# A change to a kernel

A Trainium2 kernel in raw Bass. Each change is traced through the code before it is run; then its result is given, and at the end why.

## The inputs

From the reference program:

~~~python
kernel_name = 'mk_cond_resid_d2_seqx_r8_4d8286'
_drawn_inputs = setup_inputs
def setup_inputs(seed: int=0):
    np.random.seed(seed)
    _w = jnp.asarray
    def _rec_inputs():
        import jax
        import jax.numpy as jnp
        _rk = jax.random.key(seed)
        x = -0.000125 + 0.9999 * jax.random.normal(jax.random.fold_in(_rk, 1), (64, 32, 512), jnp.float32)
        _lenS = 32 - jax.random.randint(jax.random.fold_in(_rk, 7), (64,), 0, max(1, 32 // 4) + 1, jnp.int32)
        _lenS2 = 32 - jax.random.randint(jax.random.fold_in(_rk, 8), (64,), 0, max(1, 32 // 4) + 1, jnp.int32)
        itok_B_3_7 = jax.random.randint(jax.random.fold_in(_rk, 11), (64,), 3, 8, jnp.int32)
        itok_B_0_15 = jax.random.randint(jax.random.fold_in(_rk, 12), (64,), 0, 16, jnp.int32)
        return (x, itok_B_3_7, itok_B_0_15)
    x, itok_B_3_7, itok_B_0_15 = _rec_inputs()
    def _L0_cond_setup():
        import jax, jax.numpy as jnp
        import numpy as np
        MAX_LORAS, OUT, IN = (8, 512, 512)
        B, S = (4, 256)
        key = jax.random.key(seed)
        k1, k2, k3 = jax.random.split(key, 3)
        x = jax.random.normal(k1, (B, S, IN), dtype=jnp.float32)
        weight = jax.random.normal(k2, (MAX_LORAS, OUT, IN), dtype=jnp.float32) * 0.02
        adapter_ids = jax.random.randint(k3, (B,), 0, MAX_LORAS, dtype=jnp.int32)
        return {'x': x, 'weight': weight, 'adapter_ids': adapter_ids}
    _L0_cond_all = _L0_cond_setup()
    _L0_cond_in = {k: v for k, v in _L0_cond_all.items() if k in ('weight',)}
    del _L0_cond_all
    def _L1_cond_setup():
        import jax, jax.numpy as jnp
        import numpy as np
        B, C, T = (64, 32, 512)
        S, D = (16, 32)
        key = jax.random.key(seed)
        k1, k2, k3 = jax.random.split(key, 3)
        x = jax.random.normal(k1, (B, C, T), dtype=jnp.float32)
        condition = jax.random.randint(k2, (B,), 0, S, dtype=jnp.int64)
        bound = float(np.sqrt(6.0 / C))
        weights = jax.random.uniform(k3, (S, C, D), dtype=jnp.float32, minval=-bound, maxval=bound)
        return {'x': x, 'condition': condition, 'weights': weights}
    _L1_cond_all = _L1_cond_setup()
    _L1_cond_in = {k: v for k, v in _L1_cond_all.items() if k in ('weights',)}
    del _L1_cond_all
    return {'x': x, 'itok_B_3_7': itok_B_3_7, 'itok_B_0_15': itok_B_0_15, 'L0_cond_weight': _L0_cond_in['weight'], 'L1_cond_weights': _L1_cond_in['weights']}
def setup_inputs(seed=0):
    import zlib
    import numpy as np
    out = dict(_drawn_inputs(seed))
    spreads = {}
    factors = {}
    for name, (base, spread) in spreads.items():
        noise = np.random.default_rng([zlib.crc32(name.encode()), seed]).standard_normal(out[name].shape)
        drawn = base * np.exp(spread * noise) if base else spread * noise
        out[name] = jnp.asarray(drawn.astype(out[name].dtype))
    for name, factor in factors.items():
        out[name] = (out[name] * factor).astype(out[name].dtype)
    return out
~~~

## The kernel

This version passes the check below. Lines that stand in the diff are not repeated here, as marked.

~~~python
from contextlib import ExitStack
import concourse.bass as bass
import numpy as np
from concourse import mybir
F32 = mybir.dt.float32
BF16 = mybir.dt.bfloat16
F32R = mybir.dt.float32r
I32 = mybir.dt.int32
ALU = mybir.AluOpType
AX = mybir.AxisListType
ENG = mybir.EngineType
P = 128
BATCH, CH, STEPS = 64, 32, 512
ADAPTERS, CONDS = 8, 16
ROWS = BATCH * CH
SLOTS = P // CH
CHUNKS = STEPS // P
NAT = BATCH // SLOTS
MIN_TILES = BATCH // SLOTS
MAX_TILES = (BATCH + ADAPTERS * (SLOTS - 1)) // SLOTS
ALL_SLOTS = MAX_TILES * SLOTS
U_COLS = ROWS + (SLOTS - 1) * CH
U_BANKS = 4
# ... lines 24 to 37 stand in the diff
H_ADAPTER = H_SLOT + ALL_SLOTS
H_ROW = H_ADAPTER + 1
H_BATCH = H_ROW + 1
H_END = H_BATCH + 1
T_EYE = 0
# ... lines 43 to 49 stand in the diff
        def ps(name, shape):
            return ctx.enter_context(nc.psum_tensor(name, shape, F32))
        def sem(name):
            return ctx.enter_context(nc.semaphore(name))
        x_all = sb("x_all", [P, NAT, STEPS])
        blocks = sb("blocks", [P, NAT, P])
        u_raw = sb("u_raw", [P, CHUNKS, U_COLS])
        u_hi = sb("u_hi", [P, U_RING, STEPS], F32R)
        u_lo = sb("u_lo", [P, U_RING, STEPS], F32R)
        w_raw = sb("w_raw", [P, W_RING, CHUNKS * STEPS])
        w_hi = sb("w_hi", [P, W_RING, CHUNKS * STEPS], F32R)
        w_lo = sb("w_lo", [P, W_RING, CHUNKS * STEPS], F32R)
        z_tile = sb("z_tile", [P, Z_RING, STEPS])
        head_sb = sb("head_sb", [BATCH, H_END], I32)
        eye_sb = sb("eye_sb", [P, P])
        tab_sb = sb("tab_sb", [P, T_END])
        zeros = sb("zeros", [P, STEPS], BF16)
        act_dummy = sb("act_dummy", [1, 1])
        ones_sq = sb("ones_sq", [BATCH, BATCH])
        ones_bf = sb("ones_bf", [BATCH, BATCH], BF16)
        col_32 = sb("col_32", [BATCH, 1], BF16)
        key_own = sb("key_own", [BATCH, 1])
        key_all = sb("key_all", [BATCH, BATCH])
        before = sb("before", [BATCH, BATCH], BF16)
        n_later = sb("n_later", [BATCH, 1])
        pos = sb("pos", [BATCH, 1])
        pos_row = sb("pos_row", [1, BATCH], I32)
        onehot = sb("onehot", [BATCH, ADAPTERS], BF16)
        below = sb("below", [BATCH, ADAPTERS])
        tiles = sb("tiles", [BATCH, ADAPTERS], I32)
        present = sb("present", [BATCH, ADAPTERS])
        pads = sb("pads", [BATCH, ADAPTERS])
        terms = sb("terms", [BATCH, 3, ADAPTERS])
        n_pads = sb("n_pads", [BATCH, 1])
        n_below = sb("n_below", [BATCH, 1])
        place = sb("place", [BATCH, 1])
        id_own = sb("id_own", [BATCH, 1])
        in_slot = sb("in_slot", [BATCH, ALL_SLOTS], BF16)
        at_place = sb("at_place", [BATCH, ADAPTERS], BF16)
        cols = sb("cols", [BATCH, 4], BF16)
        spare = sb("spare", [1, ALL_SLOTS])
        bases = sb("bases", [1, ALL_SLOTS])
        out_row = sb("out_row", [1, ALL_SLOTS], I32)
        meta = sb("meta", [1, MAX_TILES, M_WIDTH], I32)
        risen = sb("risen", [1, MAX_TILES])
        used = sb("used", [1, ADAPTERS], I32)
        totals = sb("totals", [1, 2], I32)
        u_ps = [ps(f"u_ps{i}", [P, STEPS]) for i in range(U_BANKS)]
        z_ps = [ps(f"z_ps{i}", [P, STEPS]) for i in range(2)]
# ... lines 99 to 105 stand in the diff
        weight_landed = [sem(f"weight_landed{k}") for k in range(ADAPTERS)]
# ... lines 107 to 115 stand in the diff
        before_ready = sem("before_ready")
        pos_ps_ready = sem("pos_ps_ready")
        pos_ready = sem("pos_ready")
        onehot_ready = sem("onehot_ready")
        counts_ready = sem("counts_ready")
        cols_ready = sem("cols_ready")
        rows_ready = sem("rows_ready")
        used_ready = sem("used_ready")
        meta_ready = sem("meta_ready")
        u_ready = sem("u_ready")
        act_moved = sem("act_moved")
        dve_moved = sem("dve_moved")
        raw_end_zeroed = sem("raw_end_zeroed")
        eye_added = sem("eye_added")
        w_hi_ready = sem("w_hi_ready")
        w_split = sem("w_split")
        u_hi_ready = sem("u_hi_ready")
        u_split = sem("u_split")
        z_ready = sem("z_ready")
        z_copied = sem("z_copied")
        z_stored = [sem(f"z_stored{i}") for i in range(Z_RING)]
        ended = sem("ended")
        def head_f(start, width=1, rows=BATCH):
# ... lines 139 to 147 stand in the diff
            return eng.value_load(totals[0:1, at:at + 1], min_val=least, max_val=largest)
        def new_place(eng, t):
            return eng.value_load(meta[0:1, t - 1, M_NEXT:M_NEXT + 1], min_val=0, max_val=ADAPTERS - 1)
        def chunk(c):
            return slice(c * STEPS, (c + 1) * STEPS)
        def chunk_of(parts, k, c):
            return parts[:, k, chunk(c)] if isinstance(k, int) else parts[:, bass.ds(k % W_RING, 1), chunk(c)].squeeze(1)
        def by_chunk(ap):
            return ap.rearrange("p (c m) -> p c m", m=P)
        def conds(n, which):
            return fours(which, head_sb[:, H_COND:H_COND + BATCH], SLOTS * n, CONDS - 1)
        def diagonal_of(n, engine, which, cond=None, slots=range(SLOTS)):
            cond = cond or conds(n, which)
            for j in slots:
                rows = slice(j * CH, (j + 1) * CH)
                weights = tab_sb[rows, T_W1:T_END].rearrange("p (s d) -> p s d", d=CH)
                last = engine.tensor_tensor(blocks[rows, n, rows], weights[:, bass.ds(cond[j], 1), :].squeeze(1),
                                            tab_sb[rows, T_EYE:T_EYE + CH], ALU.add)
# ... lines 166 to 173 stand in the diff
        @prog.sync
        def _(sp):
            sp.dma_start(head_sb[:], head).then_inc(head_landed, 16)
            def load_x(n):
                sp.dma_start(x_all[:, n, :], x[n * P:(n + 1) * P, :]).then_inc(x_landed[n], 16)
            def load_w(k):
                which = sp.value_load(used[0:1, k:k + 1], min_val=0, max_val=ADAPTERS - 1)
                for h in range(2):
                    half = slice(h * CHUNKS // 2 * STEPS, (h + 1) * CHUNKS // 2 * STEPS)
                    sp.dma_start(w_raw[:, k, half],
# ... lines 184 to 202 stand in the diff
                    load_w(k)
                    if k + 1 < W_RING:
                        load_from(k + 1)
                    sp.sem_inc(ended, 1)
            load_from(1)
            sp.wait_ge(meta_ready, 1)
            n_tiles = total(sp, 0, MIN_TILES, MAX_TILES)
            def store(t):
                to = fours(ENG.SP, out_row, SLOTS * t, (BATCH + ALL_SLOTS - 1) * CH)
                sp.wait_ge(z_copied, t + 1)
                for j in range(SLOTS if t + 1 < MIN_TILES else SLOTS // 2):
                    sp.dma_start(out[bass.ds(to[j], CH), :],
                                 z_tile[j * CH:(j + 1) * CH, t % Z_RING, :]).then_inc(z_stored[t % Z_RING], 16)
            def stored(last):
                for buf in range(Z_RING):
                    sp.wait_ge(z_stored[buf], 16 * SLOTS * ((last - buf) // Z_RING + 1))
            def store_from(t):
                store(t)
                if t + 1 == MAX_TILES:
                    stored(t)
                    return
                with sp.If(n_tiles > t + 1):
                    store_from(t + 1)
                with sp.Else():
                    stored(t)
            for t in range(MIN_TILES - 1):
                store(t)
            store_from(MIN_TILES - 1)
        @prog.gpsimd
        def _(pool):
            nc.gpsimd.memset(ones_sq[:], 1.0)
            nc.gpsimd.memset(ones_bf[:], 1.0)
            nc.gpsimd.memset(col_32[:], float(CH)).then_inc(ones_set, 1)
            for q in range(4):
                nc.gpsimd.memset(blocks[:, q * NAT // 4:(q + 1) * NAT // 4, :], 0.0).then_inc(blocks_zeroed, 1)
            def block(n):
                diagonal_of(n, nc.gpsimd, ENG.Pool).then_inc(pool_block, 1)
            half = range(SLOTS // 2)
            def diagonal(k, first, last):
                squares = w_raw[:, k % W_RING, :].rearrange("p (m c) -> p m c", c=P)
                return squares[:, first * (CHUNKS + 1):(last - 1) * (CHUNKS + 1) + 1:CHUNKS + 1, :]
            def add_eye(k, first=0, last=CHUNKS):
                ident = eye_sb[:].unsqueeze(1).broadcast_to([P, last - first, P])
                at = diagonal(k, first, last)
                nc.gpsimd.tensor_tensor(at, at, ident, ALU.add).then_inc(eye_added, 1)
            def add_eyes(k):
                for c in range(CHUNKS):
                    add_eye(k, c, c + 1)
            pool.wait_ge(head_landed, 16)
            cond = conds(0, ENG.Pool)
# ... lines 253 to 279 stand in the diff
                            pool.dma_start(w_raw[:, k % W_RING, half],
                                           w0[bass.ds(which, 1), :, half].rearrange("a p n -> p (a n)")
                                           ).then_inc(weight_landed[k], 16)
                    pool.wait_ge(weight_landed[k], 32)
                    add_eyes(k)
                    if k + 1 < ADAPTERS:
                        weights_from(k + 1)
                    pool.sem_inc(ended, 1)
            weights_from(1)
            pool.sem_inc(ended, 1)
        @prog.scalar
# ... lines 291 to 296 stand in the diff
                at = fours(ENG.Activation, pos_row, SLOTS * n, ROWS - CH)
                act.wait_ge(u_ready, n + 1)
                for j in range(SLOTS):
                    last = nc.scalar.copy(u_raw[:, :, bass.ds(at[j], CH)],
                                          by_chunk(u_ps[n % U_BANKS][:])[:, :, j * CH:(j + 1) * CH])
                last.then_inc(act_moved, 1)
# ... lines 303 to 338 stand in the diff
                out_of_psum(n)
# ... lines 340 to 364 stand in the diff
            v = nc.vector
            marked = [0]
            def mark(ins):
                marked[0] += 1
                ins.then_inc(table_step, 1)
                return marked[0]
            def after(step):
                dve.wait_ge(table_step, step)
# ... lines 373 to 378 stand in the diff
            mark(v.tensor_scalar(key_own[:], head_i(H_ADAPTER), float(BATCH), head_f(H_ROW), ALU.mult, ALU.add))
            keyed = mark(v.scalar_tensor_tensor(key_all[:], head_i(H_ALL, BATCH), float(BATCH), head_f(H_SLOT, BATCH),
                                                ALU.mult, ALU.add))
            after(keyed)
            dve.wait_ge(ones_set, 1)
            v.scalar_tensor_tensor(before[:], key_all[:], key_own[:], ones_sq[:], ALU.is_gt, ALU.mult,
                                   accum_out=n_later[:]).then_inc(before_ready, 1)
            adapter_no = head_f(H_SLOT, ADAPTERS)
            mark(v.tensor_copy(id_own[:], head_i(H_ADAPTER)))
            identified = mark(v.tensor_copy(cols[:, 2:3], head_f(H_BATCH)))
            after(identified)
            v.tensor_scalar(onehot[:], adapter_no, id_own[:], None, ALU.is_equal).then_inc(onehot_ready, 1)
            dve.wait_ge(pos_ps_ready, 1)
            v.tensor_copy(pos_row[:], z_ps[0][0:1, 0:BATCH]).then_inc(pos_ready, 1)
            mark(v.tensor_scalar(below[:], adapter_no, id_own[:], None, ALU.is_lt))
# ... lines 394 to 399 stand in the diff
            seen = mark(v.tensor_scalar(present[:], counts, 0.0, None, ALU.is_gt))
            after(tiled)
            padded = mark(v.scalar_tensor_tensor(pads[:], tiles[:], float(SLOTS), counts, ALU.mult, ALU.subtract))
            mark(v.scalar_tensor_tensor(terms[:, 0, :], counts, 1.0, below[:], ALU.mult, ALU.mult,
                                        accum_out=n_below[:]))
            after(seen)
            mark(v.scalar_tensor_tensor(terms[:, 1, :], present[:], 1.0, below[:], ALU.mult, ALU.mult,
                                        accum_out=place[:]))
# ... lines 408 to 416 stand in the diff
            mark(v.tensor_scalar(cols[:, 0:1], pos[:], float(CH), None, ALU.mult))
            mark(v.tensor_copy(cols[:, 1:2], place[:]))
            done = mark(v.tensor_scalar(cols[:, 3:4], pos[:], n_below[:], id_own[:], ALU.is_equal, ALU.mult))
            after(done)
            with nc.allow_low_precision(reason="small whole numbers"):
                v.tensor_reduce(totals[:, 0:1], tiles[0:1, :], AX.X, ALU.add).then_inc(cols_ready, 1)
                mark(v.tensor_reduce(totals[:, 1:2], present[0:1, :], AX.X, ALU.add))
            def out_of_psum(n):
                at = fours(ENG.DVE, pos_row, SLOTS * n, ROWS - CH)
                dve.wait_ge(u_ready, n + 1)
                for j in range(SLOTS):
                    last = v.tensor_copy(u_raw[:, :, bass.ds(at[j], CH)],
                                         by_chunk(u_ps[n % U_BANKS][:])[:, :, j * CH:(j + 1) * CH])
                last.then_inc(dve_moved, 1)
            def chunk_lo(k, c):
                v.tensor_tensor(chunk_of(w_lo, k, c), chunk_of(w_raw, k, c),
                                chunk_of(w_hi, k, c).bitcast(F32), ALU.subtract).then_inc(w_split, 1)
            def row(t):
                start, _, following, _ = fours(ENG.DVE, meta[:].rearrange("o t m -> o (t m)"), M_WIDTH * t, ROWS - CH)
                return start, nc.s_assert_within(following, 0, ADAPTERS - 1)
            def lo_of(k):
                with dve.If(k > 0):
                    for c in range(CHUNKS):
                        dve.wait_ge(w_hi_ready, k * CHUNKS + (c + 1))
                        chunk_lo(k, c)
            def split(t, start):
                if t >= U_RING:
                    dve.wait_ge(z_ready, t - U_RING + 1)
                raw = u_raw[:, :, bass.ds(start, P)]
                v.tensor_copy(by_chunk(u_hi[:, t % U_RING, :]), raw).then_inc(u_hi_ready, 1)
                dve.wait_ge(u_hi_ready, t + 1)
# ... lines 448 to 453 stand in the diff
            filled = mark(v.tensor_copy(meta[:, :, M_START:M_START + 2].rearrange("o t v -> o v t"),
                                        rows_ps[0:1, 0:2 * MAX_TILES].rearrange("o (v t) -> o v t", v=2)))
            spared = mark(v.scalar_tensor_tensor(spare[:], slots_ps[0:1, 0:ALL_SLOTS], 0.0,
                                                 head_f(H_SLOT, ALL_SLOTS, 1), ALU.is_equal, ALU.mult))
            based = mark(v.tensor_scalar(bases[:], slots_ps[0:1, 0:ALL_SLOTS], float(ROWS), None, ALU.add))
            after(filled)
            rose = mark(v.tensor_tensor(risen[:, 1:], meta[:, 1:, M_PLACE], meta[:, :MAX_TILES - 1, M_PLACE], ALU.is_gt))
            after(based)
            mark(v.scalar_tensor_tensor(out_row[:], spare[:], float(CH), bases[:], ALU.mult, ALU.add))
            after(rose)
# ... lines 464 to 505 stand in the diff
        def _(pe):
            pe.wait_ge(zeros_set, 1)
            def warm(times):
                for _ in range(times):
                    nc.tensor.matmul(u_ps[U_BANKS - 1][:], zeros[:, 0:P], zeros[:])
            warm(WARM_UP)
            pe.wait_ge(ones_set, 1)
            pe.wait_ge(before_ready, 1)
            nc.tensor.matmul(z_ps[0][0:1, 0:BATCH], col_32[:], before[:]).then_inc(pos_ps_ready, 1)
            def mix(n):
                pe.wait_ge(x_landed[n], 16)
                if n in BY_DVE:
                    pe.wait_ge(dve_block, BY_DVE.index(n) + 1)
                if n in BY_POOL:
# ... lines 520 to 532 stand in the diff
            def rows():
                pe.wait_ge(cols_ready, 1)
                firsts = in_slot[:].rearrange("b (t j) -> b j t", j=SLOTS)[:, 0, :]
                for i in range(2):
                    nc.tensor.matmul(rows_ps[0:1, i * MAX_TILES:(i + 1) * MAX_TILES], cols[:, i:i + 1], firsts)
                nc.tensor.matmul(slots_ps[0:1, 0:ALL_SLOTS], cols[:, 2:3], in_slot[:])
                nc.tensor.matmul(rows_ps[0:1, 64:64 + ADAPTERS], cols[:, 3:4], at_place[:]).then_inc(rows_ready, 1)
            def product(t):
                if t == 0:
# ... lines 542 to 565 stand in the diff
                if t + 1 == MAX_TILES:
                    return
                with pe.If(n_tiles > t + 1):
                    product_from(t + 1)
# ... lines 570 to 583 stand in the diff
            pe.sem_inc(ended, 1)
def kernel(x, itok_B_3_7, itok_B_0_15, L0_cond_weight, L1_cond_weights):
    import concourse.bacc as bacc
    from concourse.bass_utils import run_bass_kernel_spmd
    x = np.ascontiguousarray(x)
    id0, id1 = np.asarray(itok_B_3_7), np.asarray(itok_B_0_15)
    batch = np.arange(BATCH, dtype=np.float32)
    head = np.zeros((BATCH, H_END), np.int32)
    head[:, H_ALL:H_ALL + BATCH], head[:, H_COND:H_COND + BATCH], head[:, H_ADAPTER] = id0, id1, id0
    head[:, H_SLOT:H_SLOT + ALL_SLOTS] = np.arange(ALL_SLOTS, dtype=np.float32).view(np.int32)
    head[:, H_ROW] = batch.view(np.int32)
    head[:, H_BATCH] = (CH * (batch - BATCH)).view(np.int32)
    tab = np.zeros((P, T_END), np.float32)
    tab[:, T_EYE:T_EYE + CH] = np.tile(np.eye(CH), (SLOTS, 1))
    w1 = np.asarray(L1_cond_weights).transpose(1, 0, 2).reshape(CH, CONDS * CH)
    tab[:, T_W1:T_END] = np.tile(w1, (SLOTS, 1))
    w0 = np.asarray(L0_cond_weight).transpose(0, 2, 1).reshape(ADAPTERS, CHUNKS, P, STEPS).transpose(0, 2, 1, 3)
# ... lines 601 to 607 stand in the diff
    nc = bacc.Bacc("TRN2", target_bir_lowering=False, num_devices=1)
    args = {n: nc.dram_tensor(n, a.shape, mybir.dt.from_np(a.dtype), kind="ExternalInput").ap()
            for n, a in arrays.items()}
    out = nc.dram_tensor("out", (ROWS + ALL_SLOTS * CH, STEPS), F32, kind="ExternalOutput").ap()
    build(nc, out=out, **args)
    done = run_bass_kernel_spmd(nc, [arrays], core_ids=[0])
    return done.results[0]["out"][:ROWS].reshape(BATCH, CH, STEPS)
~~~

## The check

Each version is built for the chip and then run in the instruction-level simulator with its race detector on. The run must end, and the outputs must be finite and agree with the reference within bounds. A version can fail by a data race, a semaphore race, a deadlock, NaN or inf, wrong values, a read of memory that it has not written, or a refusal by the build. The simulator fills memory that was never written with NaN and refuses most reads of bytes that still belong to an earlier tile.

## Change 1, to the kernel above

~~~diff
--- before.py
+++ after.py
@@ -24,14 +24,14 @@
 W_RING = 4
 U_RING = 3
 Z_RING = 8
-WARM_UP, AFTER_COUNTS, AT_END = 6, 4, 2
-LAST = NAT - 1
-TO_DVE = (11, 13, 14)
-TO_ACT = tuple(n for n in range(LAST) if n not in TO_DVE)
-BY_POOL = (0, 1, 3, 4, 6, 9, 11, 13)
+WARM_UP, AFTER_COUNTS = 6, 3
+PAIR = (NAT - 2, NAT - 1)
+TO_DVE = (11, 13)
+TO_ACT = tuple(n for n in range(PAIR[0]) if n not in TO_DVE)
+BY_POOL = (0, 1, 2, 4, 6, 9, 11, 13, 15)
 BY_DVE = (0,) + tuple(n for n in range(NAT) if n not in BY_POOL)
-POOL_FIRST = 8
-HI_AFTER = {8: 1, 10: 3, 12: 4}
+HI_AFTER = {9: 1, 10: 2, 12: 3}
+LO_BY_DVE = 1
 H_ALL = 0
 H_COND = H_ALL + BATCH
 H_SLOT = H_COND + BATCH
@@ -43,7 +43,7 @@
 T_W1 = T_EYE + CH
 T_END = T_W1 + CONDS * CH
 M_START, M_PLACE, M_NEXT, M_WIDTH = 0, 1, 2, 4
-def build(nc, x, head, eye, tab, w0, out):
+def build(nc, x, head, tab, w0, out):
     with ExitStack() as ctx:
         def sb(name, shape, dt=F32):
             return ctx.enter_context(nc.sbuf_tensor(name, shape, dt))
@@ -99,7 +99,8 @@
         rows_ps = ps("rows_ps", [P, STEPS])
         slots_ps = ps("slots_ps", [P, STEPS])
         head_landed = sem("head_landed")
-        eye_landed = sem("eye_landed")
+        eye_zeroed = sem("eye_zeroed")
+        eye_made = sem("eye_made")
         tab_landed = sem("tab_landed")
         x_landed = [sem(f"x_landed{n}") for n in range(NAT)]
         chunk_landed = [sem(f"chunk_landed{c}") for c in range(CHUNKS)]
@@ -107,9 +108,11 @@
         blocks_zeroed = sem("blocks_zeroed")
         pool_block = sem("pool_block")
         dve_block = sem("dve_block")
-        u_chunk_ready = sem("u_chunk_ready")
-        chunk_moved = sem("chunk_moved")
+        pair_ready = sem("pair_ready")
+        act_half_moved = sem("act_half_moved")
+        dve_half_moved = sem("dve_half_moved")
         u_hi_chunk = sem("u_hi_chunk")
+        first_lo = sem("first_lo")
         zeros_set = sem("zeros_set")
         ones_set = sem("ones_set")
         table_step = sem("table_step")
@@ -139,9 +142,9 @@
             return head_sb[0:rows, start:start + width].bitcast(F32)
         def head_i(start, width=1, rows=BATCH):
             return head_sb[0:rows, start:start + width]
-        def fours(engine, row, at, largest):
+        def fours(engine, row, at, largest, count=SLOTS):
             _, values = nc.values_load_multi_w_load_instructions(
-                row[0:1, at:at + SLOTS], engines=[engine], min_val=0, max_val=largest,
+                row[0:1, at:at + count], engines=[engine], min_val=0, max_val=largest,
                 skip_runtime_bounds_check_because="made on the chip from counts of the 64 batches")
             return values
         def total(eng, at, least, largest):
@@ -166,8 +169,10 @@
             return last
         def halves(h):
             return slice(h * CHUNKS // 2, (h + 1) * CHUNKS // 2)
-        def last_bank(c):
-            return (u_ps[LAST % U_BANKS], slots_ps, z_ps[1], z_ps[1])[c]
+        def pair_bank(i, h):
+            return ((slots_ps, rows_ps), (u_ps[PAIR[0] % U_BANKS], u_ps[PAIR[1] % U_BANKS]))[h][i]
+        def pair_at(which):
+            return fours(which, pos_row, SLOTS * PAIR[0], ROWS - CH, 2 * SLOTS)
         def moved_before(n):
             return (TO_ACT if n in TO_ACT else TO_DVE).index(n) + 1
         prog = ctx.enter_context(nc.Block())
@@ -184,19 +189,21 @@
                                  w0[bass.ds(which, 1), :, half].rearrange("a p n -> p (a n)")
                                  ).then_inc(weight_landed[k], 16)
             sp.dma_start(tab_sb[:], tab).then_inc(tab_landed, 16)
-            for n in range(6):
-                load_x(n)
-            sp.dma_start(eye_sb[:], eye).then_inc(eye_landed, 16)
-            for n in range(6, 13):
+            for n in range(13):
                 load_x(n)
             sp.wait_ge(used_ready, 1)
             which = sp.value_load(used[0:1, 0:1], min_val=0, max_val=ADAPTERS - 1)
-            for c in range(CHUNKS):
+            def load_chunk(c):
                 sp.dma_start(w_raw[:, 0, chunk(c)],
                              w0[bass.ds(which, 1), :, chunk(c)].rearrange("a p n -> p (a n)")
                              ).then_inc(chunk_landed[c], 16)
-            for n in range(13, NAT):
-                load_x(n)
+            load_chunk(0)
+            load_chunk(1)
+            load_x(13)
+            load_chunk(2)
+            load_x(14)
+            load_x(15)
+            load_chunk(3)
             n_used = total(sp, 1, 1, ADAPTERS)
             def load_from(k):
                 with sp.If(n_used > k):
@@ -253,27 +260,31 @@
             pool.wait_ge(blocks_zeroed, 4)
             pool.wait_ge(tab_landed, 16)
             diagonal_of(0, nc.gpsimd, ENG.Pool, cond, half).then_inc(pool_block, 1)
-            for n in BY_POOL[1:POOL_FIRST]:
+            for n in BY_POOL[1:]:
                 block(n)
-            pool.wait_ge(eye_landed, 16)
-            pool.wait_ge(pool_block, POOL_FIRST)
-            for c in range(CHUNKS):
+            def eye_first(c):
                 pool.wait_ge(chunk_landed[c], 16)
                 add_eye(0, c, c + 1)
-            pool.wait_ge(eye_added, CHUNKS)
-            for n in BY_POOL[POOL_FIRST:]:
-                block(n)
-            for c in range(CHUNKS):
+            def lo_first(c):
                 pool.wait_ge(w_hi_ready, c + 1)
                 nc.gpsimd.tensor_tensor(chunk_of(w_lo, 0, c), chunk_of(w_raw, 0, c),
                                         chunk_of(w_hi, 0, c).bitcast(F32), ALU.subtract).then_inc(w_split, 1)
+            pool.wait_ge(eye_made, 1)
+            pool.wait_ge(pool_block, len(BY_POOL))
+            eye_first(0)
+            eye_first(1)
+            lo_first(0)
+            eye_first(2)
+            eye_first(3)
+            lo_first(2)
+            lo_first(3)
             pool.wait_ge(meta_ready, 1)
-            pool.wait_ge(pool_block, len(BY_POOL))
             n_used = total(pool, 1, 1, ADAPTERS)
             def weights_from(k):
                 with pool.If(n_used > k):
                     if k >= W_RING:
-                        pool.wait_ge(w_split, CHUNKS * (k - W_RING + 1))
+                        pool.wait_ge(w_split, CHUNKS * (k - W_RING + 1) - 1)
+                        pool.wait_ge(first_lo, 1)
                         which = pool.value_load(used[0:1, k:k + 1], min_val=0, max_val=ADAPTERS - 1)
                         for h in range(2):
                             half = slice(h * CHUNKS // 2 * STEPS, (h + 1) * CHUNKS // 2 * STEPS)
@@ -291,6 +302,12 @@
         def _(act):
             act.wait_ge(zeros_set, 1)
             nc.scalar.copy(act_dummy[:], zeros[0:1, 0:1])
+            act.wait_ge(eye_zeroed, 1)
+            act.wait_ge(tab_landed, 16)
+            for j in range(SLOTS):
+                rows = slice(j * CH, (j + 1) * CH)
+                last = nc.scalar.copy(eye_sb[rows, rows], tab_sb[rows, T_EYE:T_EYE + CH])
+            last.then_inc(eye_made, 1)
             def out_of_psum(n):
                 if n == 0:
                     act.wait_ge(pos_ready, 1)
@@ -303,36 +320,39 @@
             def hi_first(c):
                 act.wait_ge(eye_added, c + 1)
                 nc.scalar.copy(chunk_of(w_hi, 0, c), chunk_of(w_raw, 0, c)).then_inc(w_hi_ready, 1)
-            def hi_of(t):
-                k = new_place(act, t)
+            def hi_of(t, k):
                 with act.If(k > 0):
                     if t >= W_RING:
                         act.wait_ge(z_ready, t - W_RING + 1)
                     for c in range(CHUNKS):
                         act.wait_ge(eye_added, k * CHUNKS + (c + 1))
                         nc.scalar.copy(chunk_of(w_hi, k, c), chunk_of(w_raw, k, c)).then_inc(w_hi_ready, 1)
+            def out_rows(t):
+                return fours(ENG.Activation, out_row, SLOTS * t, (BATCH + ALL_SLOTS - 1) * CH)
             def z_out(t):
-                if t + 1 >= MIN_TILES:
-                    to = fours(ENG.Activation, out_row, SLOTS * t, (BATCH + ALL_SLOTS - 1) * CH)
                 act.wait_ge(z_ready, t + 1)
                 if t >= Z_RING:
                     act.wait_ge(z_stored[t % Z_RING], 16 * SLOTS * (t // Z_RING))
                 nc.scalar.copy(z_tile[:, t % Z_RING, :], z_ps[t % 2][:]).then_inc(z_copied, 1)
-                if t + 1 >= MIN_TILES:
-                    act.wait_ge(z_copied, t + 1)
-                    for j in range(SLOTS // 2, SLOTS):
-                        act.dma_start(out[bass.ds(to[j], CH), :],
-                                      z_tile[j * CH:(j + 1) * CH, t % Z_RING, :]).then_inc(z_stored[t % Z_RING], 16)
-            def step(t):
-                if t + 2 < MAX_TILES:
-                    hi_of(t + 2)
+            def store_rest(t, to):
+                act.wait_ge(z_copied, t + 1)
+                for j in range(SLOTS // 2, SLOTS):
+                    act.dma_start(out[bass.ds(to[j], CH), :],
+                                  z_tile[j * CH:(j + 1) * CH, t % Z_RING, :]).then_inc(z_stored[t % Z_RING], 16)
+            def step(t, k):
+                if t + 3 < MAX_TILES:
+                    hi_of(t + 3, k)
                 z_out(t)
-            def step_from(t):
-                step(t)
+                if t + 4 < MAX_TILES:
+                    return new_place(act, t + 4)
+            def step_from(t, k, to):
+                k = step(t, k)
+                then = out_rows(t + 1) if t + 1 < MAX_TILES else None
+                store_rest(t, to)
                 if t + 1 == MAX_TILES:
                     return
                 with act.If(n_tiles > t + 1):
-                    step_from(t + 1)
+                    step_from(t + 1, k, then)
                     act.sem_inc(ended, 1)
             made = 0
             for n in TO_ACT:
@@ -340,25 +360,28 @@
                 while made < HI_AFTER.get(n, 0):
                     hi_first(made)
                     made += 1
-            at = fours(ENG.Activation, pos_row, SLOTS * LAST, ROWS - CH)
+            at = pair_at(ENG.Activation)
+            for i in range(2):
+                act.wait_ge(pair_ready, i + 1)
+                for j in range(SLOTS):
+                    last = nc.scalar.copy(u_raw[:, halves(0), bass.ds(at[i * SLOTS + j], CH)],
+                                          by_chunk(pair_bank(i, 0)[:])[:, halves(0), j * CH:(j + 1) * CH])
+            last.then_inc(act_half_moved, 1)
+            act.wait_ge(raw_end_zeroed, 1)
+            act.wait_ge(dve_moved, len(TO_DVE))
+            act.wait_ge(act_moved, len(TO_ACT))
+            act.wait_ge(act_half_moved, 1)
             for c in range(CHUNKS // 2):
-                act.wait_ge(u_chunk_ready, c + 1)
-                for j in range(SLOTS):
-                    last = nc.scalar.copy(u_raw[:, c, bass.ds(at[j], CH)],
-                                          by_chunk(last_bank(c)[:])[:, c, j * CH:(j + 1) * CH])
-                last.then_inc(chunk_moved, 1)
-                if c == 0:
-                    act.wait_ge(raw_end_zeroed, 1)
-                    act.wait_ge(dve_moved, len(TO_DVE))
-                    act.wait_ge(act_moved, len(TO_ACT))
-                act.wait_ge(chunk_moved, c + 1)
                 nc.scalar.copy(u_hi[:, 0, c * P:(c + 1) * P], u_raw[:, c, 0:P]).then_inc(u_hi_chunk, 1)
+            hi_first(CHUNKS - 1)
             act.wait_ge(meta_ready, 1)
-            hi_of(1)
+            for t in (1, 2):
+                hi_of(t, new_place(act, t))
             n_tiles = total(act, 0, MIN_TILES, MAX_TILES)
+            k = new_place(act, 3)
             for t in range(MIN_TILES - 1):
-                step(t)
-            step_from(MIN_TILES - 1)
+                k = step(t, k)
+            step_from(MIN_TILES - 1, k, out_rows(MIN_TILES - 1))
             act.sem_inc(ended, 1)
         @prog.vector
         def _(dve):
@@ -373,6 +396,7 @@
             v.memset(zeros[:], 0.0).then_inc(zeros_set, 1)
             v.memset(u_raw[:, :, ROWS:U_COLS], 0.0).then_inc(raw_end_zeroed, 1)
             emptied = mark(v.memset(meta[:], 0))
+            v.memset(eye_sb[:], 0.0).then_inc(eye_zeroed, 1)
             def block(n):
                 diagonal_of(n, v, ENG.DVE).then_inc(dve_block, 1)
             dve.wait_ge(head_landed, 16)
@@ -394,6 +418,9 @@
             dve.wait_ge(before_ready, 1)
             placed = mark(v.tensor_scalar(pos[:], n_later[:], -1.0, float(BATCH - 1), ALU.mult, ALU.add))
             cond = conds(0, ENG.DVE)
+            dve.wait_ge(blocks_zeroed, 4)
+            dve.wait_ge(tab_landed, 16)
+            diagonal_of(0, v, ENG.DVE, cond, range(SLOTS // 2, SLOTS)).then_inc(dve_block, 1)
             dve.wait_ge(counts_ready, 1)
             counts = z_ps[1][0:BATCH, 0:ADAPTERS]
             tiled = mark(v.tensor_scalar(tiles[:], counts, 1.0 / SLOTS, 0.5 - 0.5 / SLOTS, ALU.mult, ALU.add))
@@ -408,9 +435,6 @@
             after(padded)
             summed = mark(v.scalar_tensor_tensor(terms[:, 2, :], pads[:], 1.0, below[:], ALU.mult, ALU.mult,
                                                  accum_out=n_pads[:]))
-            dve.wait_ge(blocks_zeroed, 4)
-            dve.wait_ge(tab_landed, 16)
-            diagonal_of(0, v, ENG.DVE, cond, range(SLOTS // 2, SLOTS)).then_inc(dve_block, 1)
             after(summed)
             mark(v.tensor_scalar(in_slot[:], head_f(H_SLOT, ALL_SLOTS), pos[:], n_pads[:], ALU.subtract, ALU.is_equal))
             mark(v.tensor_scalar(at_place[:], adapter_no, place[:], None, ALU.is_equal))
@@ -448,6 +472,7 @@
                 v.tensor_tensor(by_chunk(u_lo[:, t % U_RING, :]), raw,
                                 by_chunk(u_hi[:, t % U_RING, :].bitcast(F32)), ALU.subtract).then_inc(u_split, 1)
             block(BY_DVE[1])
+            block(BY_DVE[2])
             dve.wait_ge(rows_ready, 1)
             v.tensor_copy(used[:], rows_ps[0:1, 64:64 + ADAPTERS]).then_inc(used_ready, 1)
             after(emptied)
@@ -464,42 +489,49 @@
             final = mark(v.tensor_tensor(meta[:, :MAX_TILES - 1, M_NEXT], meta[:, 1:, M_PLACE], risen[:, 1:], ALU.mult))
             after(final)
             v.memset(risen[:, 0:1], 0.0).then_inc(meta_ready, 1)
-            for n in BY_DVE[2:]:
+            for n in BY_DVE[3:]:
                 block(n)
-            for n in TO_DVE:
-                out_of_psum(n)
-            n_tiles = total(dve, 0, MIN_TILES, MAX_TILES)
-            (_, new), (start, following) = row(0), row(1)
-            at = fours(ENG.DVE, pos_row, SLOTS * LAST, ROWS - CH)
-            dve.wait_ge(u_ready, LAST + 1)
-            for j in range(SLOTS):
-                last = v.tensor_copy(u_raw[:, halves(1), bass.ds(at[j], CH)],
-                                     by_chunk(z_ps[1][:])[:, halves(1), j * CH:(j + 1) * CH])
-            last.then_inc(dve_moved, 1)
+            _, _, new, _, start, _, following, _ = fours(ENG.DVE, meta[:].rearrange("o t m -> o (t m)"), 0,
+                                                         ROWS - CH, 2 * M_WIDTH)
+            new, following = (nc.s_assert_within(k, 0, ADAPTERS - 1) for k in (new, following))
+            at = pair_at(ENG.DVE)
+            out_of_psum(TO_DVE[0])
+            dve.wait_ge(w_hi_ready, LO_BY_DVE + 1)
+            v.tensor_tensor(chunk_of(w_lo, 0, LO_BY_DVE), chunk_of(w_raw, 0, LO_BY_DVE),
+                            chunk_of(w_hi, 0, LO_BY_DVE).bitcast(F32), ALU.subtract).then_inc(first_lo, 1)
+            out_of_psum(TO_DVE[1])
+            for i in range(2):
+                dve.wait_ge(pair_ready, 3 + i)
+                for j in range(SLOTS):
+                    last = v.tensor_copy(u_raw[:, halves(1), bass.ds(at[i * SLOTS + j], CH)],
+                                         by_chunk(pair_bank(i, 1)[:])[:, halves(1), j * CH:(j + 1) * CH])
+            last.then_inc(dve_half_moved, 1)
             dve.wait_ge(raw_end_zeroed, 1)
             dve.wait_ge(act_moved, len(TO_ACT))
-            dve.wait_ge(dve_moved, len(TO_DVE) + 1)
+            dve.wait_ge(dve_moved, len(TO_DVE))
+            dve.wait_ge(dve_half_moved, 1)
             raw, high = u_raw[:, :, 0:P], by_chunk(u_hi[:, 0, :])
             v.tensor_copy(high[:, halves(1)], raw[:, halves(1)]).then_inc(u_hi_ready, 1)
-            dve.wait_ge(chunk_moved, CHUNKS // 2)
+            dve.wait_ge(act_half_moved, 1)
             dve.wait_ge(u_hi_chunk, CHUNKS // 2)
             dve.wait_ge(u_hi_ready, 1)
             v.tensor_tensor(by_chunk(u_lo[:, 0, :]), raw, high.bitcast(F32), ALU.subtract).then_inc(u_split, 1)
-            def step(t, now, later):
+            def step(t, now, new):
                 split(t, now)
                 if t + 1 < MAX_TILES:
                     ahead = row(t + 1)
-                    lo_of(later)
+                    lo_of(new)
                     return ahead
-            def step_from(t, now, later):
+            def step_from(t, now, new):
                 with dve.If(n_tiles > t):
-                    ahead = step(t, now, later)
+                    ahead = step(t, now, new)
                     if t + 1 < MAX_TILES:
                         step_from(t + 1, *ahead)
                     dve.sem_inc(ended, 1)
             lo_of(new)
             for t in range(1, MIN_TILES):
                 start, following = step(t, start, following)
+            n_tiles = total(dve, 0, MIN_TILES, MAX_TILES)
             step_from(MIN_TILES, start, following)
             dve.sem_inc(ended, 1)
         @prog.tensor
@@ -520,13 +552,25 @@
                     pe.wait_ge(pool_block, BY_POOL.index(n) + 1)
                 if n >= U_BANKS:
                     pe.wait_ge(act_moved if n - U_BANKS in TO_ACT else dve_moved, moved_before(n - U_BANKS))
-                for c in range(CHUNKS):
-                    result = last_bank(c) if n == LAST else u_ps[n % U_BANKS]
+                mixed(n, range(CHUNKS), u_ps[n % U_BANKS]).then_inc(u_ready, 1)
+            def mixed(n, chunks, result):
+                for c in chunks:
                     last = nc.tensor.matmul(result[:, c * P:(c + 1) * P],
                                             x_all[:, n, c * P:(c + 1) * P], blocks[:, n, :])
-                    if n == LAST and c < CHUNKS // 2:
-                        last.then_inc(u_chunk_ready, 1)
-                last.then_inc(u_ready, 1)
+                return last
+            def mix_pair():
+                pe.wait_ge(meta_ready, 1)
+                for i, n in enumerate(PAIR):
+                    pe.wait_ge(x_landed[n], 16)
+                    if n in BY_DVE:
+                        pe.wait_ge(dve_block, BY_DVE.index(n) + 1)
+                    if n in BY_POOL:
+                        pe.wait_ge(pool_block, BY_POOL.index(n) + 1)
+                    mixed(n, range(CHUNKS // 2), pair_bank(i, 0)).then_inc(pair_ready, 1)
+                for i, n in enumerate(PAIR):
+                    held = n - U_BANKS
+                    pe.wait_ge(act_moved if held in TO_ACT else dve_moved, moved_before(held))
+                    mixed(n, range(CHUNKS // 2, CHUNKS), pair_bank(i, 1)).then_inc(pair_ready, 1)
             def counts():
                 pe.wait_ge(onehot_ready, 1)
                 nc.tensor.matmul(z_ps[1][0:BATCH, 0:ADAPTERS], ones_bf[:], onehot[:]).then_inc(counts_ready, 1)
@@ -542,24 +586,36 @@
                     k = 0
                 else:
                     k = pe.value_load(meta[0:1, t, M_PLACE:M_PLACE + 1], min_val=0, max_val=ADAPTERS - 1)
-                    pe.wait_ge(w_split, k * CHUNKS + CHUNKS)
+                    pe.wait_ge(w_split, k * CHUNKS + (CHUNKS - 1))
+                    pe.wait_ge(first_lo, 1)
                 if t > 0:
                     pe.wait_ge(u_hi_ready, t + 1)
                 if t >= 2:
                     pe.wait_ge(z_copied, t - 1)
                 u = t % U_RING
+                def add(u_part, w_part, c, first=False, last=False):
+                    return nc.tensor.matmul(z_ps[t % 2][:], u_part[:, u, c * P:(c + 1) * P], chunk_of(w_part, k, c),
+                                            start=first, stop=last)
+                if t == 0:
+                    for c in range(CHUNKS):
+                        pe.wait_ge(u_hi_chunk, c + 1) if c < CHUNKS // 2 else pe.wait_ge(u_hi_ready, 1)
+                        pe.wait_ge(w_hi_ready, c + 1)
+                        add(u_hi, w_hi, c, first=(c == 0))
+                        if c + 1 < CHUNKS:
+                            pe.wait_ge(first_lo, 1) if c == LO_BY_DVE else pe.wait_ge(w_split, 1 if c == 0 else 2)
+                            add(u_hi, w_lo, c)
+                    pe.wait_ge(u_split, 1)
+                    for c in range(CHUNKS):
+                        add(u_lo, w_hi, c)
+                    pe.wait_ge(w_split, CHUNKS - 1)
+                    add(u_hi, w_lo, CHUNKS - 1, last=True).then_inc(z_ready, 1)
+                    return
                 for c in range(CHUNKS):
-                    of = slice(c * P, (c + 1) * P)
-                    if t == 0:
-                        pe.wait_ge(u_hi_chunk, c + 1) if c < CHUNKS // 2 else pe.wait_ge(u_hi_ready, 1)
-                        pe.wait_ge(w_split, c + 1)
-                    nc.tensor.matmul(z_ps[t % 2][:], u_hi[:, u, of], chunk_of(w_hi, k, c), start=(c == 0), stop=False)
-                    nc.tensor.matmul(z_ps[t % 2][:], u_hi[:, u, of], chunk_of(w_lo, k, c), start=False, stop=False)
+                    add(u_hi, w_hi, c, first=(c == 0))
+                    add(u_hi, w_lo, c)
                 pe.wait_ge(u_split, t + 1)
                 for c in range(CHUNKS):
-                    of = slice(c * P, (c + 1) * P)
-                    last = nc.tensor.matmul(z_ps[t % 2][:], u_lo[:, u, of], chunk_of(w_hi, k, c),
-                                            start=False, stop=(c == CHUNKS - 1))
+                    last = add(u_lo, w_hi, c, last=(c == CHUNKS - 1))
                 last.then_inc(z_ready, 1)
             def product_from(t):
                 product(t)
@@ -570,14 +626,11 @@
                     pe.sem_inc(ended, 1)
             counts()
             warm(AFTER_COUNTS)
-            for n in range(NAT):
-                if n == LAST:
-                    pe.wait_ge(meta_ready, 1)
+            for n in range(PAIR[0]):
                 mix(n)
-                if n == 0:
+                if n == 1:
                     rows()
-            for _ in range(AT_END):
-                nc.tensor.matmul(rows_ps[:], zeros[:, 0:P], zeros[:])
+            mix_pair()
             n_tiles = total(pe, 0, MIN_TILES, MAX_TILES)
             for t in range(MIN_TILES):
                 product(t) if t + 1 < MIN_TILES else product_from(t)
@@ -601,7 +654,6 @@
     arrays = {
         "x": x.reshape(ROWS, STEPS),
         "head": head,
-        "eye": np.eye(P, dtype=np.float32),
         "tab": tab,
         "w0": np.ascontiguousarray(w0).reshape(ADAPTERS, P, CHUNKS * STEPS),
     }
~~~

### Trace

1. The hunks, in order.
- Constants: `PAIR=(14,15)`, `TO_DVE=(11,13)`, `TO_ACT` = 0..10 and 12 (12 entries), `BY_POOL` has 9 entries, `BY_DVE` becomes (0,3,5,7,8,10,12,14), `HI_AFTER={9:1,10:2,12:3}`, `LO_BY_DVE=1`.
- `eye` leaves the inputs. `eye_zeroed`, `eye_made`, `pair_ready`, `act_half_moved`, `dve_half_moved` and `first_lo` are new; `u_chunk_ready` and `chunk_moved` go.
- `fours` gains `count`; `pair_bank` uses `slots_ps`, `rows_ps`, `u_ps[2]`, `u_ps[3]`.
- SP: order of x and weight-chunk loads.
- Pool: all blocks first, then eye and lo of chunks 0, 2, 3; `w_split` thresholds drop by one.
- ACT: builds `eye_sb`, moves half of the pair, looks three tiles ahead, loads registers earlier.
- DVE: zeroes `eye_sb`, block 0 earlier, lo of chunk 1, half of the pair.
- PE: `mixed`, `mix_pair`, a reordered `product(0)`, `rows()` after mix 1, no `AT_END`.

2. Who writes `eye_sb` before Pool reads it? DVE `v.memset(eye_sb[:], 0.0)` increments `eye_zeroed`. ACT waits for it and for `tab_landed`, then copies four 32-partition diagonal squares; `tab[:, T_EYE:...]` is `np.eye(CH)` tiled four times, so the result is the 128 identity. Start partitions are 0/32/64/96, SBUF to SBUF on ACT. Pool waits `eye_made` 1 before `eye_first(0)`. The increment sits on the fourth copy; the Trainium skill's PSUM page calls the ScalarE queue strict FIFO. Closed.

3. Blocks. Pool increments `pool_block` once for block 0 and 8 times in `BY_POOL[1:]`, so `wait_ge(pool_block, 9)` is met. DVE: block 0 (1), 3 (2), 5 (3), then `BY_DVE[3:]` gives 7,8,10,12,14 (4 to 8). PE's waits by `index(n)+1` match. The moved DVE block 0 still waits `blocks_zeroed` 4 and `tab_landed`, and `cond` is loaded just before. Neither wait depends on PE, which is held at `counts` only by `onehot_ready`, already incremented.

4. Is there a cycle round `rows()`? PE runs mix 0 (DVE 1, Pool 1), mix 1 (Pool 2), then waits `cols_ready`. DVE reaches `cols_ready` with only `counts_ready` from PE. DVE waits `rows_ready` after blocks 3 and 5, neither needing PE. SP waits `used_ready` before x 13..15; PE needs those only at mix 13. No cycle.

5. PSUM reuse. For n=4..13, PE waits for n-4: n=13 needs `act_moved` 10. First half of the pair writes `slots_ps` and `rows_ps` columns 0..255. DVE reads those banks in `used`, `filled`, `spared`, `based`. Could PE overwrite early? `mix_pair` begins with `pe.wait_ge(meta_ready, 1)`, and `meta_ready` is incremented after `after(final)`, later than every one of these reads in DVE order, with `table_step` counted through `final`. Closed.

6. Second half: n=14 writes `u_ps[2]`, whose last holder is 10, so `act_moved` ≥ 11; n=15 writes `u_ps[3]`, holder 11, so `dve_moved` ≥ 1. ACT reads `slots_ps` at `pair_ready` 1 while PE writes `rows_ps`; DVE reads `u_ps[2]` at 3 while PE writes `u_ps[3]`. Each bank has one engine at a time. ACT reads columns 0..255 and DVE 256..511, exactly what was written. No mix product accumulates across matmuls, so clearing bits in the bank costs nothing.

7. `u_raw` completeness. ACT writes chunks 0,1 and DVE chunks 2,3 for 14 and 15. `pair_at` reads `pos_row` 56..63, within 64; `at[i*4+j]` fits. ACT's `u_hi` copies wait `raw_end_zeroed`, `dve_moved` 2, `act_moved` 12, `act_half_moved` 1. DVE's half waits `act_moved` 12, `dve_moved` 2, `dve_half_moved` 1, and the full subtraction also waits `act_half_moved` and `u_hi_chunk` 2. Later `split(t)` is on DVE after those waits.

8. First weight, as a timeline. Pool: eye 0, eye 1, lo 0 (w_hi 1), eye 2, eye 3, lo 2 (w_hi 3), lo 3 (w_hi 4). ACT: hi 0 after 9, hi 1 after 10, hi 2 after 12, hi 3 after the u_hi chunks. Can hi 2 wait on a blocked Pool? It needs `eye_added` 3, beyond lo 0, which needs only hi 0. DVE waits `w_hi_ready` 2 between out 11 and out 13; hi 1 needs mix 10 and `eye_added` 2, neither waiting on DVE's out 13. ACT's hi 3 needs `dve_moved` 2, which follows. No cycle.

9. `w_split` now totals 3 for place 0 and 4 for each later place. Could DVE's increments for place 1 satisfy PE's `wait_ge(w_split, 2)` or 3 early? DVE waits `w_hi_ready` 5; ACT gave it after `eye_added` 5; Pool issues that add after lo 3. Pool's cores are not barriered between instructions, but the `eye_added` chain is completion of a later Pool instruction whose cores each finished lo 3's share first. PE at place k waits 4k+3: k=1 gives 7 = 3+4. The slot reload at k=4 waits 3 plus `first_lo`, so all four lo reads of slot 0 are over; k=5 waits 7.

10. `product(0)`: terms are hi·hi 0..3, hi·lo 0..2, lo·hi 0..3, hi·lo 3: all 12, start only on the first, stop on the last. Waits: `w_hi_ready` c+1, lo 0 at `w_split` 1, lo 1 at `first_lo`, lo 2 at 2, lo 3 at 3. Pool's order 0,2,3 agrees. `z_ps[1]` is next written at product 1, after `meta_ready`, hence after the counts reads.

11. Lookahead. ACT does places of tiles 1 and 2, loads 3; `step(0)` handles tile 3 and returns `new_place(4)`; `step(18)` handles 21 and returns nothing, since 22 is not below `MAX_TILES`. `hi_of(t+3)` waits `z_ready` t, meaning product t-1. That product needs `z_copied` t-2, given in step t-3, and DVE lo for tile t-1, from earlier hi. A place k at tile t+3 needs lo of k-4, whose first tile is at most t-1. So it proceeds. Overwriting slot k%4 is safe: k-4 ends by tile t-1, completed at `z_ready` t. Tiles past the end have place 0, hence `risen` 0 and no work.

12. Registers and indices. DVE's eight-value load from `meta` at 0 yields next of tile 0 at index 2, start and next of tile 1 at 4 and 6, as unpacked; it follows `after(final)`. `out_rows(t+1)` ends at slot 88. ACT stores halves 2,3 for t ≥ 15 while SP stores 0,1, so the `z_stored` counts remain 64 per tile. Live values stay at a couple of dozen on DVE; the Trainium skill does not say a register limit.

13. Forecast: no fault found. The riskiest access is PE's early write to `rows_ps` and `slots_ps`, closed by `pe.wait_ge(meta_ready, 1)`; next is the split `w_split`/`first_lo` count, closed by the `eye_added` chain. What remains is register pressure and detector strictness about chained orders.

Verdict before the run: it passes the check (chance of passing: 86 in 100).

### Result

The version passed the check. It also gave the right result on a Trainium2 chip.

## Why change 1 passed

A near version failed with a data race:

~~~text
RaceCondition: Serialization hazard (Pool instruction with Q7 core 0 reading SBUF partitions 32-47 then Pool instruction with Q7 core 2 reading SBUF partitions 32-47): the earlier instruction is Pool instruction #44 and engine Pool is only synchronized with Pool instructions through #18 when the current instruction issues; two Q7 cores both reading, or both writing, the same 16 SBUF partitions at the same time can corrupt data and hang the Pool engine (seen on trn2 hardware). Make the Pool engine wait for the earlier instruction's completion before it issues the current one.
Earlier instruction:
[cut]
~~~

From that version to this one:

~~~diff
--- before.py
+++ after.py
@@ -271,4 +271,5 @@
                                         chunk_of(w_hi, 0, c).bitcast(F32), ALU.subtract).then_inc(w_split, 1)
             pool.wait_ge(eye_made, 1)
+            pool.wait_ge(pool_block, len(BY_POOL))
             eye_first(0)
             eye_first(1)
@@ -279,5 +280,4 @@
             lo_first(3)
             pool.wait_ge(meta_ready, 1)
-            pool.wait_ge(pool_block, len(BY_POOL))
             n_used = total(pool, 1, 1, ADAPTERS)
             def weights_from(k):
~~~

The fragile place is Pool's switch from block instructions to full-width ones. `diagonal_of` issues `tensor_tensor` on `rows = slice(j * CH, (j + 1) * CH)`. Q7 cores are counted from the operand's start partition, so for j=1 core 0 serves partitions 32-47. `eye_first(0)` works on all 128 partitions from 0, where core 2 serves 32-47.

The message states the deciding rule: two cores both reading, or both writing, the same 16 partitions at once can corrupt data and hang Pool, so the earlier instruction's completion must be awaited. The Trainium skill adds that consecutive Pool instructions are no barrier between cores.

Here `pool.wait_ge(pool_block, len(BY_POOL))` stands before `eye_first(0)`. It waits for 9, one increment per block, the last on the final block's last add. The near version had that wait only after `meta_ready`; `eye_made` comes from ACT and orders no Pool instruction. Its message names core 0 then core 2 on 32-47, with Pool synchronized only through #18; the only Pool adds that start at partition 32 are the j=1 block adds, and the first full-width instruction that reads SBUF after them is the first eye add.

The kernel before the change had `pool.wait_ge(pool_block, POOL_FIRST)` there and `pool.wait_ge(eye_added, CHUNKS)` before the loop over `BY_POOL[POOL_FIRST:]`, which was empty because `BY_POOL` had 8 entries. In the new version no block follows the eye adds either, the eye and lo instructions share one core map, and each `lo_first(c)` waits `w_hi_ready` c+1, which ACT gives only after `eye_added` c+1, so the second wait is not needed.

The trace in hindsight. The pass was forecast without its main protection. Step 3 counted "`wait_ge(pool_block, 9)` is met" but never asked what the wait orders; step 9 noted that Pool's cores are not barriered, yet no step compared the core maps of 32-partition and 128-partition operands. Step 13 is false in "The riskiest access is PE's early write to `rows_ps` and `slots_ps`": the near run broke at Pool's blocks-to-eye switch. Step 4 is false in "with only `counts_ready` from PE": DVE also waits `pos_ps_ready`, which PE increments before `counts()`, so no cycle arises. The other counts hold. Step 12's "couple of dozen" registers was a guess. The pass settles its register doubt and step 13's detector doubt for this version.

To carry over. When Pool work is reordered so that instructions starting at partition 32, 64 or 96 come next to ones starting at 0, map cores to partitions for both and find a Pool wait on the earlier one's completion.
